# A change to a kernel

A Trainium2 kernel in raw Bass. Each change is traced through the code before it is run; then its result is given, and at the end why.

## The inputs

From the reference program:

~~~python
kernel_name = 'mk_cond_resid_d4_seqx_r4_8c9947'
~~~

The reference program's inputs, by name, type and shape:

~~~text
x: float32 [16, 256, 256]
cond_1024: float32 [16, 256]
L0_cond_position: float32 [256, 4, 2]
L0_cond_mod_w: float32 [256, 768]
L0_cond_mod_b: float32 [768]
L0_cond_w_qkv: float32 [256, 768]
L0_cond_w_out: float32 [256, 256]
L0_cond_q_norm_w: float32 [16]
L0_cond_k_norm_w: float32 [16]
L1_cond_W_f: float32 [256, 256]
L1_cond_b_f: float32 [256]
L1_cond_W_i: float32 [256, 256]
L1_cond_b_i: float32 [256]
L1_cond_W_h: float32 [256, 256]
L1_cond_b_h: float32 [256]
L2_cond_gate_w: float32 [768, 4]
L2_cond_gate_b: float32 [4]
L2_cond_time_w: float32 [256, 8]
L2_cond_time_b: float32 [8]
L2_cond_ew1: float32 [4, 256, 1024]
L2_cond_eb1: float32 [4, 1024]
L2_cond_ew2: float32 [4, 1024, 256]
L2_cond_eb2: float32 [4, 256]
L2_cond_sw1: float32 [256, 1024]
L2_cond_sb1: float32 [1024]
L2_cond_sw2: float32 [1024, 256]
L2_cond_sb2: float32 [256]
L3_cond_Wx: float32 [256, 256]
L3_cond_Wh: float32 [256, 256]
L3_cond_b: float32 [256]
~~~

## The kernel

This version passes the check below. Parts that the changes do not touch are left out, as marked.

~~~python
import concourse.bass as bass
from concourse import mybir
from contextlib import ExitStack
P = 128
B, T, D = 16, 256, 256
DC = D // P
TC = T // P
HEADS, HD = 16, 16
HP = HEADS // 2
SLOT = 64
NE, F = 4, 1024
FC = F // P
# ... lines 13 to 21 left out
def later(b):
    return not isinstance(b, int) or b > 0
PRIMED = 1
class Steps:
    def __init__(self, eng, sem, base=0):
        self.eng, self.sem, self.base, self.n, self.last = eng, sem, base, 0, None
    def op(self, ins, sem=None, value=None):
        if sem is None:
            self.n += 1
            sem, value = self.sem, self.base + self.n
        ins.then_inc(sem, 1)
        self.last = (sem, value)
    def fence(self):
        self.eng.wait_ge(*self.last)
    def link(self, ins, sem=None, value=None):
        self.op(ins, sem, value)
        self.fence()
# ... lines 39 to 53 left out
def build(nc, x_tok, x_dm, small_in, mod_w, w_qkv, w_out, w_fih, ew1, ew2, sw1, sw2, wx, wh, out):
    fp32, fp32r = mybir.dt.float32, mybir.dt.float32r
    ALU, ACT, AX = mybir.AluOpType, mybir.ActivationFunctionType, mybir.AxisListType
    hold = ExitStack()
    def sb(stack, name, shape, dt=fp32):
        return stack.enter_context(nc.sbuf_tensor(name, shape, dt))
    def ps(stack, name, shape):
        return stack.enter_context(nc.psum_tensor(name, shape, fp32))
    def sem(stack, name):
        return stack.enter_context(nc.semaphore(name))
    with hold:
        XT = sb(hold, "XT", [P, DC, B, T])
        small = sb(hold, "small", [P, SMALL_W])
        ident = sb(hold, "ident", [P, P])
        silu = sb(hold, "silu", [P, DC, B])
        eps8 = sb(hold, "eps8", [P, 1])
        later_loaded = sem(hold, "later_loaded")
        pieces_out = [sem(hold, f"pieces_out{q}") for q in range(2)]
        halves = nc.dram_tensor("weight_halves", (NE + 1, 2, P, 2, DC * F), fp32).ap()
        def vec(name, a=None, z=None):
# ... lines 74 to 83 stand in the diff
    sb, ps, sem, vec = (env[k] for k in ("sb", "ps", "sem", "vec"))
    XT, small, ident, silu, eps8 = (env[k] for k in ("XT", "small", "ident", "silu", "eps8"))
    int32 = mybir.dt.int32
    st = ExitStack()
    with st:
        xn = sb(st, "xn", [P, B, TC, D])
# ... lines 90 to 125 left out
        wparts = sb(st, "wparts", [P, 2, 2, PIECE])
# ... lines 127 to 129 left out
        small_in_s, w_in, modw_in, xT_in = (sem(st, n) for n in ("small_in_s", "w_in", "modw_in", "xT_in"))
        x_in = [sem(st, f"x_in{q}") for q in range(4)]
        pool_ready, sig_ready, mod_mm, silu_ready, dve_ready = (
            sem(st, n) for n in ("pool_ready", "sig_ready", "mod_mm", "silu_ready", "dve_ready"))
        dve_step, root_step, norm_step, act_step, pool_step = (
            sem(st, n) for n in ("dve_step", "root_step", "norm_step", "act_step", "pool_step"))
        raw_saved, ln_ready, rs_ready, v_done, mrows_done, mrows_read = (
            sem(st, n) for n in ("raw_saved", "ln_ready", "rs_ready", "v_done", "mrows_done", "mrows_read"))
        half_low = sem(st, "half_low")
        xh_ready, x_rows, hT_ready, v_ready, sq_ready, sq_used, y_ready, ya_ready = (
            sem(st, n) for n in ("xh_ready", "x_rows", "hT_ready", "v_ready", "sq_ready", "sq_used",
                                 "y_ready", "ya_ready"))
        slots_act, slots_pool, hi_ready, nm_ready, max_moved, pv_done, oraw_ready, half_projected = (
            sem(st, n) for n in ("slots_act", "slots_pool", "hi_ready", "nm_ready", "max_moved", "pv_done", "oraw_ready",
                                 "half_projected"))
        full = [sem(st, f"full{k}") for k in range(ROT_BANKS)]
        free = [sem(st, f"free{k}") for k in range(ROT_BANKS)]
        pieces_in = [sem(st, f"pieces_in{q}") for q in range(2)]
        pieces_split, piece_hi = sem(st, "pieces_split"), sem(st, "piece_hi")
# ... lines 149 to 165 left out
        def store_piece(sp, n):
            sp.wait_ge(pieces_split, n + 1)
            sp.dma_start(piece(n)[1], wparts[:, n % 2]).then_inc(env["pieces_out"][n % 2], 16)
        def split_piece(pool, n):
            pool.wait_ge(pieces_in[n % 2], 16 * (n // 2 + 1))
            if n >= 2:
                pool.wait_ge(env["pieces_out"][n % 2], 16 * (n // 2))
# ... lines 173 to 193 left out
        block = st.enter_context(nc.Block())
        @block.sync
        def _(sp):
            x_view = env["x_tok"].rearrange("b (c p) d -> p b c d", p=P)
            sp.dma_start(small[:, :], env["small_in"]).then_inc(small_in_s, 16)
            sp.dma_start(xn[:, 0:4], x_view[:, 0:4]).then_inc(x_in[0], 16)
            sp.dma_start(modw[:], env["mod_w"].rearrange("(c p) n -> p c n", p=P)).then_inc(modw_in, 16)
            sp.dma_start(wqkv[:], env["w_qkv"].rearrange("(c p) n -> p c n", p=P)).then_inc(w_in, 16)
            for q in range(1, 4):
                sp.dma_start(xn[:, 4 * q:4 * q + 4], x_view[:, 4 * q:4 * q + 4]).then_inc(x_in[q], 16)
            sp.dma_start(wout[:], env["w_out"].rearrange("(c p) n -> p c n", p=P)).then_inc(xT_in, 16)
            for c in range(DC):
                sp.dma_start(XT[:, c], env["x_dm"][c * P:(c + 1) * P]).then_inc(xT_in, 16)
            later = env["later_loaded"]
            sp.dma_start(env["wfih_sb"][:], env["w_fih"].rearrange("(c p) n -> p c n", p=P)).then_inc(later, 16)
            def one(r, par):
                if has(r, 1):
                    sp.wait_ge(mrows_read, r + 2)
                    for s in range(2):
                        row = SLOT * s + 3 * HD
                        sp.dma_start(QT[row:row + 1, 1 - par].bitcast(fp32), mT[s * HP:(s + 1) * HP, :].bitcast(fp32))\
                            .then_inc(max_moved, 16)
                for n in range(pieces_to(r - 1), pieces_to(r)):
                    store_piece(sp, n)
                    if n + 2 < PIECES:
                        load_piece(sp, n + 2)
            for n in range(2):
                load_piece(sp, n)
# ... lines 222 to 227 stand in the diff
            s.link(nc.gpsimd.memset(ident[:], 0.0))
            s.op(nc.gpsimd.affine_select(out=ident[:], in_=ident[:], compare_op=ALU.not_equal, fill=1.0, base=0,
# ... lines 230 to 243 left out
            def rotate(b):
# ... lines 245 to 259 left out
                nc.gpsimd.tensor_tensor(yav, yav, yb[:].rearrange("p t q h j -> p (t q) h j"), ALU.add).then_inc(ya_ready, 1)
# ... lines 261 to 269 left out
        def _(act):
            act.wait_ge(small_in_s, 16)
            nc.scalar.activation(sig[:].rearrange("p c b -> p (c b)"), vec("cond"), ACT.Sigmoid).then_inc(sig_ready, 1)
            nc.scalar.preload_act_table_set("natural_log_exp_and_others")
            def root(b):
# ... lines 275 to 279 left out
                nc.scalar.activation(rs[:], var[:], ACT.Ln, bias=eps6[:, 0:1], scale=1.0 / HD).then_inc(ln_ready, 1)
                act.wait_ge(ln_ready, b + 1)
                nc.scalar.activation(rs[:], rs[:], ACT.Exp, scale=-0.5).then_inc(rs_ready, 1)
            def modulate(b):
# ... lines 284 to 287 left out
                for c in range(DC):
                    i = nc.scalar.activation(hT[:, b % 3, c], pA[:, c * T:(c + 1) * T], ACT.Identity,
                                             bias=modT[:, c, bass.ds(b, 1)], scale=modT[:, DC + c, bass.ds(b, 1)])
                    s.op(i) if c == 0 else s.op(i, hT_ready, b + 1)
            def save_raw(r):
# ... lines 293 to 296 left out
                nc.scalar.copy(qkraw[:], pR[k][:]).then_inc(free[k], 1)
# ... lines 298 to 318 left out
            def more_high_parts():
                nc.scalar.copy(slots[:, :, 0, :, 2 * HD:3 * HD], ya[:, :, 0]).then_inc(slots_act, 1)
                nc.scalar.copy(slots[:, :, 1, :, HD:2 * HD], ya[:, :, 1]).then_inc(slots_act, 2)
            def save(r, quad):
                act.wait_ge(pv_done, QUADS * r + quad + 1)
                nc.scalar.copy(oraw[:, quad], pO[:, 0:T]).then_inc(oraw_ready, 1)
            def max_row(r):
# ... lines 326 to 328 left out
                nc.scalar.copy(mT[:, :], pO[0:HEADS, T:2 * T]).then_inc(mrows_read, 1)
# ... lines 330 to 336 left out
            def one(r, par):
# ... lines 338 to 365 left out
                if has(r, -1):
                    await_full(act, r, "out_rows")
                    k = bank_of("out_rows")
                    nc.scalar.copy(oT[:].rearrange("p c t -> p (c t)"), pR[k][:, 0]).then_inc(free[k], 1)
# ... lines 370 to 386 left out
        def _(dve):
# ... lines 388 to 413 left out
            nc.vector.tensor_tensor(silu[:].rearrange("p c b -> p (c b)"), sig[:].rearrange("p c b -> p (c b)"),
                                    vec("cond"), ALU.mult).then_inc(silu_ready, 1)
            dve.wait_ge(x_in[0], 16)
            token_norms(0, 4)
            def normalise(b):
                if later(b):
                    dve.wait_ge(x_rows, b)
                for t in range(TC):
                    n = TC * b + t
                    nc.vector.tensor_scalar(xh[:, t], xn[:, bass.ds(b, 1), t].rearrange("p o d -> p (o d)"),
                                            rstd[:, bass.ds(n, 1)], nmr[:, bass.ds(n, 1)], ALU.mult, ALU.add).then_inc(xh_ready, 1)
# ... lines 425 to 533 left out
        def _(pe):
# ... lines 535 to 717 left out
def recurrence(nc, env):
    fp32, ALU, ACT = (env[k] for k in ("fp32", "ALU", "ACT"))
    sb, ps, sem, vec = (env[k] for k in ("sb", "ps", "sem", "vec"))
    XT, eps8, wfih = (env[k] for k in ("XT", "eps8", "wfih_sb"))
    N = 2 * T
    UNITS = B
    st = ExitStack()
    with st:
# ... lines 726 to 731 left out
        after = sb(st, "after", [P, 2, T + 1])
# ... lines 733 to 737 left out
        constants, products, gates, summed, inverse, normed, kept, new_ready, scanned, hid_ready, added = (
            sem(st, n) for n in ("constants", "products", "gates", "summed", "inverse", "normed", "kept", "new_ready", "scanned",
                                 "hid_ready", "added"))
        i_products, f_products, log_ready, seed_ready, refined = (
            sem(st, n) for n in ("i_products", "f_products", "log_ready", "seed_ready", "refined"))
        block = st.enter_context(nc.Block())
        zeros = pz[:, 0:T]
# ... lines 745 to 750 stand in the diff
            for n in range(UNITS):
                p, u = n // 2, n % 2
                for g, done in ((1, i_products), (0, f_products), (2, products)):
                    if n >= 2:
                        if g == 1:
                            pe.wait_ge(inverse, n - 1)
                        elif g == 2:
                            pe.wait_ge(new_ready, n - 1)
                    for c in range(DC):
                        i = nc.tensor.matmul(pg[n % 2][:, g], wfih[:, c, g * D + u * P:g * D + (u + 1) * P],
                                             XT[:, c, 2 * p:2 * p + 2], start=(c == 0), stop=(c == DC - 1))
                    i.then_inc(done, 1)
        @block.scalar
        def _(act):
            def open_gates(n):
                u, q = n % 2, n % 2
                act.wait_ge(i_products, n + 1)
                if n >= 2:
                    act.wait_ge(new_ready, n - 1)
                    act.wait_ge(kept, n - 1)
                nc.scalar.activation(ig[:, q], pg[q][:, 1], ACT.Sigmoid, bias=vec("b_i", u, u + 1)).then_inc(gates, 1)
                act.wait_ge(f_products, n + 1)
                nc.scalar.activation(fg[:, q], pg[q][:, 0], ACT.Sigmoid, bias=vec("b_f", u, u + 1)).then_inc(gates, 1)
                act.wait_ge(gates, 3 * n + 1)
                nc.scalar.activation(ie[:, q], ig[:, q], ACT.Identity, bias=eps8[:, 0:1]).then_inc(gates, 1)
            def seed(n):
                q = n % 2
                act.wait_ge(summed, n + 1)
                nc.scalar.activation(pg[q][:, 1], total[:, q], ACT.Ln).then_inc(log_ready, 1)
                act.wait_ge(log_ready, n + 1)
                nc.scalar.activation(pg[q][:, 1], pg[q][:, 1], ACT.Exp, scale=-1.0).then_inc(seed_ready, 1)
                nc.scalar.preload_act_table_set("sigmoid_and_others")
            def add_eps(n):
                q = n % 2
                act.wait_ge(normed, 2 * n + 2)
                if n >= 2:
                    act.wait_ge(hid_ready, n - 1)
                nc.scalar.activation(keep[:, q], fg[:, q], ACT.Identity, bias=eps8[:, 0:1]).then_inc(kept, 1)
            for n in range(-1, UNITS):
                if n + 1 < UNITS:
                    open_gates(n + 1)
                    nc.scalar.preload_act_table_set("natural_log_exp_and_others")
                    seed(n + 1)
                if n >= 0:
                    add_eps(n)
        @block.gpsimd
        def _(pool):
            def add_gates(n):
                pool.wait_ge(gates, 3 * (n + 1))
                nc.gpsimd.tensor_tensor(total[:, n % 2], fg[:, n % 2], ie[:, n % 2], ALU.add).then_inc(summed, 1)
            def normalise(n):
                q = n % 2
                pool.wait_ge(inverse, n + 1)
                nc.gpsimd.tensor_tensor(ig[:, q], ig[:, q], inv[:, q], ALU.mult).then_inc(normed, 1)
                nc.gpsimd.tensor_tensor(fg[:, q], fg[:, q], inv[:, q], ALU.mult).then_inc(normed, 1)
            def add_to_x(n):
                p, u, q = n // 2, n % 2, n % 2
                pool.wait_ge(hid_ready, n + 1)
                pool.wait_ge(products, 2 * (p + 1))
                xv = XT[:, u, 2 * p:2 * p + 2]
                nc.gpsimd.tensor_tensor(xv, xv, start[:, q].rearrange("p (j t) -> p j t", j=2), ALU.add).then_inc(added, 1)
                pool.wait_ge(added, 2 * n + 1)
                nc.gpsimd.tensor_tensor(xv, xv, hid[:, q].rearrange("p (j t) -> p j t", j=2), ALU.add).then_inc(added, 1)
            add_gates(0)
            for n in range(UNITS):
                if n + 1 < UNITS:
                    add_gates(n + 1)
                normalise(n)
                if n > 0:
                    add_to_x(n - 1)
            add_to_x(UNITS - 1)
        @block.vector
        def _(dve):
# ... lines 824 to 826 left out
            def invert(n):
# ... lines 828 to 832 left out
                nc.vector.scalar_tensor_tensor(out=inv[:, q], in0=inv[:, q], scalar=2.0, in1=pg[q][:, 1],
                                               op0=ALU.add, op1=ALU.mult).then_inc(inverse, 1)
            def new_info(n):
# ... lines 836 to 840 left out
                nc.vector.scalar_tensor_tensor(out=pn[:], in0=pg[q][:, 2], scalar=vec("b_h", u, u + 1), in1=ig[:, q],
                                               op0=ALU.add, op1=ALU.mult).then_inc(new_ready, 1)
# ... lines 843 to 866 left out
CH = 16
NCH = T // CH
PIECE = 512
PIECES = 8 * (NE + 1)
TOP = 2
def experts(nc, env):
    fp32, fp32r, ALU, ACT, AX = (env[k] for k in ("fp32", "fp32r", "ALU", "ACT", "AX"))
    sb, ps, sem, vec = (env[k] for k in ("sb", "ps", "sem", "vec"))
# ... lines 875 to 880 stand in the diff
    with st:
        xhi = sb(st, "xhi", [P, DC, B, T], fp32r)
        xlo = sb(st, "xlo", [P, DC, B, T], fp32r)
        w1 = sb(st, "w1", [P, 2, 2, DC, F], fp32r)
        w2 = sb(st, "w2", [P, 2, 2, FC, D], fp32r)
        w_in = [[[sem(st, f"w{w}_in{h}{q}") for q in range(2)] for h in range(2)] for w in (1, 2)]
# ... lines 887 to 892 stand in the diff
                if n >= 2:
                    sp.wait_ge(up, FC * (n - 2) + hi)
                sp.dma_start(w1[:, n % 2, :, :, lo * P:hi * P].bitcast(fp32).rearrange("p v c f -> p (v c) f"),
                             src[:, 0].rearrange("o p v (c f) -> p (o v c) f", c=DC)[:, :, lo * P:hi * P]).then_inc(w_in[0][h][n % 2], 16)
                if n >= 2:
                    sp.wait_ge(down, FC * (n - 2) + hi)
                sp.dma_start(w2[:, n % 2, :, lo:hi].bitcast(fp32).rearrange("p v c d -> p v (c d)"),
                             src[:, 1, :, :, lo * D:hi * D].rearrange("o p v n -> p (o v) n")).then_inc(w_in[1][h][n % 2], 16)
        with ExitStack() as routed:
            g = sb(routed, "g", [P, RING, T])
            ghi = sb(routed, "ghi", [P, RING, T], fp32r)
# ... lines 904 to 919 stand in the diff
            chosen = sb(routed, "chosen", [P, JOBS])
# ... lines 921 to 932 stand in the diff
                sem(routed, n) for n in ("gate_in", "gate_mm", "exp_in", "exp_done", "tables", "chosen_ready", "b1_ready", "x_hi",
                                         "x_split", "biased"))
            dve_step = sem(routed, "dve_step3")
# ... lines 936 to 941 stand in the diff
                    sp.wait_ge(env["pieces_out"][q], 16 * (PIECES // 2))
                sp.wait_ge(chosen_ready, 1)
                for n in range(JOBS):
                    e = sp.value_load(which[0:1, n:n + 1], min_val=0, max_val=NE - 1)
                    load_weights(sp, n, halves[bass.ds(e, 1)], up_done, down_done)
                load_weights(sp, JOBS, halves[NE:NE + 1], up_done, down_done)
            @block.gpsimd
            def _(pool):
                nc.gpsimd.memset(ones[:], 1.0).then_inc(tables, 1)
                nc.gpsimd.memset(earlier[:], 0.0).then_inc(tables, 1)
                for e in range(NE):
                    nc.gpsimd.memset(number[:, e:e + 1], float(e)).then_inc(tables, 1)
                pool.wait_ge(tables, 2 + NE)
                for e in range(1, NE):
# ... lines 956 to 963 stand in the diff
                    act.wait_ge(up_done, t + 1)
                    if t >= RING:
                        act.wait_ge(lo_done, t - RING + 1)
                    nc.scalar.activation(g[:, t % RING], ph[t % RING][:, 0:T], ACT.Gelu_apprx_tanh, bias=b1[:, n, f:f + 1]).then_inc(gelu_done, 1)
            @block.vector
            def _(dve):
                s = Steps(dve, dve_step)
                for n, (a, z) in enumerate(SEG):
                    for c in range(DC):
                        s.op(nc.vector.reduce_sum(segs[:, n, c], XT[:, c, :, a:z], AX.X))
                s.fence()
                s.op(nc.vector.tensor_tensor(agg[:, 1], segs[:, 0], segs[:, 2], ALU.add))
                s.link(nc.vector.tensor_tensor(agg[:, 2], segs[:, 1], segs[:, 2], ALU.add))
                s.link(nc.vector.tensor_tensor(agg[:, 0], agg[:, 1], segs[:, 1], ALU.add))
                sizes = [z - a for a, z in SEG]
# ... lines 979 to 988 stand in the diff
                s.op(nc.vector.tensor_tensor(lg[:], pgate.rearrange("p (b e) -> p b e", e=NE),
                                             vec("gate_b").unsqueeze(1).broadcast_to([P, B, NE]), ALU.add))
                s.link(nc.vector.tensor_tensor(md[:], ptime.rearrange("p (b e) -> p b e", e=2 * NE),
                                               vec("time_b").unsqueeze(1).broadcast_to([P, B, 2 * NE]), ALU.add))
                s.link(nc.vector.scalar_tensor_tensor(out=lg[:], in0=md[:, :, 0:NE], scalar=1.0, in1=lg[:], op0=ALU.add, op1=ALU.mult))
                s.link(nc.vector.tensor_tensor(lg[:], lg[:], md[:, :, NE:2 * NE], ALU.add))
                s.link(nc.vector.reduce_max(red[:], lg[:], AX.X))
                nc.vector.tensor_tensor(lg[:], lg[:], red[:].unsqueeze(2).broadcast_to([P, B, NE]), ALU.subtract).then_inc(exp_in, 1)
                dve.wait_ge(exp_done, 1)
                s.link(nc.vector.reduce_sum(red[:], lg[:], AX.X))
                s.link(nc.vector.reciprocal(red[:], red[:]))
# ... lines 1000 to 1011 stand in the diff
                pairs = sel[:].rearrange("p b k e -> p (b k) e")
                products = tmp[:].rearrange("p b k e -> p (b k) e")
                s.link(nc.vector.tensor_tensor(products, pairs, number[:].unsqueeze(1).broadcast_to([P, JOBS, NE]), ALU.mult))
# ... lines 1015 to 1024 stand in the diff
                    dve.wait_ge(x_hi, b + 1)
                    nc.vector.tensor_tensor(xlo[:, :, b], xv, xhi[:, :, b].bitcast(fp32), ALU.subtract).then_inc(x_split, 1)
                split_x(0)
                def coefficients():
# ... lines 1029 to 1042 left out
                    for n in range(4):
                        for k, seen in enumerate(KEPT):
# ... lines 1045 to 1047 left out
                            for c in range(DC):
                                bias = vec("eb2", e * DC + c, e * DC + c + 1)
                                if n == 0:
                                    s.op(nc.vector.tensor_scalar(bt[:, c, :, k], we[:, :, e], bias, vec("sb2", c, c + 1), ALU.mult, ALU.add))
                                else:
                                    s.op(nc.vector.scalar_tensor_tensor(out=bt[:, c, :, k], in0=we[:, :, e], scalar=bias,
                                                                        in1=bt[:, c, :, k], op0=ALU.mult, op1=ALU.add))
                        s.fence()
# ... lines 1056 to 1061 stand in the diff
                def split_hidden(t):
                    dve.wait_ge(gelu_done, t + 1)
                    if t >= RING:
                        dve.wait_ge(down_done, t - RING + 1)
                    nc.vector.tensor_copy(ghi[:, t % RING], g[:, t % RING]).then_inc(hi_done, 1)
                    dve.wait_ge(hi_done, t + 1)
                    nc.vector.tensor_tensor(glo[:, t % RING], g[:, t % RING], ghi[:, t % RING].bitcast(fp32), ALU.subtract).then_inc(lo_done, 1)
                def add_y(n):
                    b = n // TOP
                    dve.wait_ge(down_done, FC * (n + 1))
# ... lines 1072 to 1080 left out
                work = coefficients()
# ... lines 1082 to 1090 left out
                    if f == 7 and n % TOP == 0:
                        add_biases(n // TOP)
# ... lines 1093 to 1098 stand in the diff
                    nc.tensor.matmul(pgate, ones[:], prod[:, k].rearrange("p b e -> p (b e)"), start=(k == 0), stop=(k == 3 * DC - 1))
# ... lines 1100 to 1105 stand in the diff
                    if t >= RING:
                        pe.wait_ge(gelu_done, t - RING + 1)
                    if f == 0:
                        pe.wait_ge(x_split, n // TOP + 1)
                    if f % (FC // 2) == 0:
                        pe.wait_ge(w_in[0][2 * f // FC][n % 2], 16 * (n // 2 + 1))
# ... lines 1112 to 1119 left out
                def down(t):
                    n, f = t // FC, t % FC
# ... lines 1122 to 1127 stand in the diff
                    for m in range(DC):
                        whi, wlo = (w2[:, n % 2, v, f, m * P:(m + 1) * P] for v in range(2))
                        dst = py[n % 2][:, m, 0:T]
# ... lines 1131 to 1140 left out
def shared_and_rnn(nc, env, ex):
    fp32, fp32r, ALU, ACT = (env[k] for k in ("fp32", "fp32r", "ALU", "ACT"))
    sb, ps, sem, vec = (env[k] for k in ("sb", "ps", "sem", "vec"))
    XT, out = env["XT"], env["out"]
    xhi, xlo, w1, w2, wx, wh = (ex[k] for k in ("xhi", "xlo", "w1", "w2", "wx_sb", "wh_sb"))
    N = B * CH
    BUF = TOP * B % 2
    QD = 4
    QW = P // QD
# ... lines 1150 to 1164 stand in the diff
        py = ps(st, "pys", [P, DC, 512])
        pr = [ps(st, f"pr{q}", [P, 512]) for q in range(2)]
        steps = [t[:, 0:DC * QW] for t in pr]
        bias_tile = sb(st, "bias_tile", [P, DC * QW])
        bias_rows, bias_kept, bias_set = (sem(st, n) for n in ("bias_rows", "bias_kept", "bias_set"))
        zeroed, row1_set, h_ready, step_done, pre_ready, half_added, x_ready = (
            sem(st, n) for n in ("zeroed", "row1_set", "h_ready", "step_done", "pre_ready", "half_added", "x_ready"))
        up_ok, gelu_ok, hi_ok, lo_ok, down_ok = (sem(st, n) for n in ("up_ok", "gelu_ok", "hi_ok", "lo_ok", "down_ok"))
        staged_done, out_done = ([sem(st, f"{n}{s}") for s in range(2)] for n in ("staged_done", "out_done"))
        block = st.enter_context(nc.Block())
        def quad(w, j):
            return w.rearrange("p (k q) -> p k q", q=P)[:, :, QW * j:QW * (j + 1)]
# ... lines 1177 to 1183 stand in the diff
            return at
# ... lines 1185 to 1195 stand in the diff
                splits_in[k + 1 if k >= 0 else k].append((c, f))
            k = down_step(c)
# ... lines 1198 to 1201 left out
        def _(pe):
# ... lines 1203 to 1217 left out
                        nc.tensor.matmul(dst[QW * j:QW * (j + 1)], xc[:, s, k, at:at + 2].rearrange("p t b -> p (t b)"), quad(wx[:, k], j),
                                         start=False, stop=False, skip_group_check=True)
# ... lines 1220 to 1226 stand in the diff
                            nc.tensor.matmul(dst, whi, xhi[:, k][xs], start=(k == 0), stop=False)
                            yield
# ... lines 1229 to 1231 left out
                            if k == DC - 1:
                                i.then_inc(up_ok, 1)
# ... lines 1234 to 1241 stand in the diff
                            whi, wlo = (w2[:, BUF, v, f, m * P:(m + 1) * P] for v in range(2))
                            dst = py[:, m, 0:N]
# ... lines 1244 to 1247 left out
                            i = nc.tensor.matmul(dst, wlo, hi, start=False, stop=(f == FC - 1))
                            if m == DC - 1:
# ... lines 1250 to 1263 stand in the diff
                dst = half_pair.rearrange("p (k q) -> p k q", q=QW)
# ... lines 1265 to 1272 stand in the diff
                if k % 2 == 0 and k // 2 + 1 < PAIRS:
                    drive(k // 2 + 1)
                for _ in range(quota(k)):
                    next(work, None)
        @block.scalar
        def _(act):
            def recur(k):
                q, s, at = k // CH // 2, k // CH % 2, k % CH
                act.wait_ge(pre_ready, k + 1)
                if at == 0:
                    act.wait_ge(staged_done[s], 2 * PRIMED + 2 * q)
                nc.scalar.activation(hs[:, s, at, :, half(at + 1)], preT[:, k % 2].rearrange("p (c b) -> p c b", c=DC)[:, :, half(k)],
                                     ACT.Tanh).then_inc(h_ready, 1)
            for k in range(-1, T):
# ... lines 1287 to 1300 stand in the diff
                dve.wait_ge(bias_kept, 1)
                for p in range(2):
                    nc.vector.tensor_copy(steps[p], bias_tile[:]).then_inc(bias_set, 1)
            def recur(k):
                dve.wait_ge(step_done, k + 1)
                nc.vector.transpose(preT[:, k % 2], steps[k // 2 % 2]).then_inc(pre_ready, 1)
                if k % 2 == 1 and k // 2 + 2 < PAIRS:
# ... lines 1308 to 1343 stand in the diff
                for e in range(2):
                    nc.gpsimd.tensor_tensor(staged[:, s, e::2], xc[:, s, :, e::2].rearrange("p c t b -> p t c b"),
                                            hs[:, s, e::2, :, half(e + 1)], ALU.add).then_inc(staged_done[s], 1)
            with pool.Fori(0, NCH // 2) as i:
                stage(i, 0)
                stage(i, 1)
        @block.sync
        def _(sp):
            for s in range(2):
                sp.sem_inc(staged_done[s], 2 * PRIMED)
                sp.sem_inc(out_done[s], 16 * PRIMED)
            for signal in (gelu_ok, lo_ok, down_ok):
                sp.sem_inc(signal, RING)
            def send(q, s):
                sp.wait_ge(staged_done[s], 2 * PRIMED + 2 * q + 2)
                sp.dma_start(out[bass.ds(2 * q + s, 1)].rearrange("o p n -> p (o n)"), staged[:, s].rearrange("p t c b -> p (t c b)"))\
                    .then_inc(out_done[s], 16)
            with sp.Fori(0, NCH // 2) as i:
                send(i, 0)
                send(i, 1)
            for s in range(2):
                sp.wait_ge(out_done[s], 16 * PRIMED + 16 * (NCH // 2))
# ... lines 1366 to 1406 left out
~~~

## The check

Each version is built for the chip and then run in the instruction-level simulator with its race detector on. The run must end, and the outputs must be finite and agree with the reference within bounds. A version can fail by a data race, a semaphore race, a deadlock, NaN or inf, wrong values, a read of memory that it has not written, or a refusal by the build. The simulator fills memory that was never written with NaN and refuses most reads of bytes that still belong to an earlier tile. The race detector takes semaphore waits and drains, with what follows from them, as order. Queue order serves between TensorE's matmuls and transposes, except in the row-tile case below; on another engine it does not order a compute instruction's write after an earlier compute instruction's read, whatever the distance. It also counts as data races, when nothing orders them, two engines on one PSUM bank and 32-partition quadrant, reads included; two matmuls from different row tiles of one tiling mode into one bank and quadrant; and two Pool instructions in which different Q7 cores both read or both write the same 16 partitions, the cores being counted from each operand's start partition. A wait on an engine's compute instruction covers its earlier compute instructions. Most reads of SBUF or PSUM bytes last written under another tensor's name are refused, padding included.

## Change 1, to the kernel above

~~~diff
--- before.py
+++ after.py
@@ -74,10 +74,12 @@
             at = SMALL_AT[name]
             width = dict(SMALL)[name]
             return small[:, at + (a or 0):at + (width if z is None else z)]
-        with ExitStack() as early:
-            wfih_sb = sb(early, "wfih_sb", [P, DC, 3 * D])
-            attention(nc, locals())
-            recurrence(nc, locals())
+        wfih_sb = sb(hold, "wfih_sb", [P, DC, 3 * D])
+        shared_in = sem(hold, "shared_in")
+        attention(nc, locals())
+        raw1 = sb(hold, "raw1", [P, DC, F])
+        raw2 = sb(hold, "raw2", [P, FC, D])
+        recurrence(nc, locals())
         experts(nc, locals())
 def attention(nc, env):
     fp32, fp32r, ALU, ACT, AX = (env[k] for k in ("fp32", "fp32r", "ALU", "ACT", "AX"))
@@ -222,6 +224,8 @@
             for r in ROUNDS:
                 one(r, r % 2)
             sp.wait_ge(max_moved, 32 * B)
+            for q in range(2):
+                sp.wait_ge(env["pieces_out"][q], 16 * (PIECES // 2))
         @block.gpsimd
         def _(pool):
             s = Steps(pool, pool_step)
@@ -745,6 +749,10 @@
         h0 = vec("cond").rearrange("p (c b) -> p c b", c=DC)
         def half(v, j):
             return v[:, j * T:(j + 1) * T]
+        @block.sync
+        def _(sp):
+            sp.dma_start(env["raw1"][:], env["sw1"].rearrange("(c p) n -> p c n", p=P)).then_inc(env["shared_in"], 16)
+            sp.dma_start(env["raw2"][:], env["sw2"].rearrange("(c p) n -> p c n", p=P)).then_inc(env["shared_in"], 16)
         @block.tensor
         def _(pe):
             pe.wait_ge(env["later_loaded"], 16)
@@ -875,6 +883,7 @@
     XT, silu, halves = (env[k] for k in ("XT", "silu", "halves"))
     int32 = mybir.dt.int32
     JOBS = TOP * B
+    EARLY = 6
     TICKS = JOBS * FC
     RING = 4
     st = ExitStack()
@@ -887,6 +896,9 @@
         wx_sb = sb(st, "wx_sb", [P, DC, D])
         wh_sb = sb(st, "wh_sb", [P, DC, D])
         wxh_in = sem(st, "wxh_in")
+        raw1, raw2 = env["raw1"], env["raw2"]
+        y0 = raw1[:, :, 0:T]
+        up_first, gelu_first, down_first, y_kept = (sem(st, n) for n in ("up_first", "gelu_first", "down_first", "y_kept"))
         def load_weights(sp, n, src, up, down):
             for h in range(2):
                 lo, hi = h * FC // 2, (h + 1) * FC // 2
@@ -904,16 +916,16 @@
             glo = sb(routed, "glo", [P, RING, T], fp32r)
             segs = sb(routed, "segs", [P, 3, DC, B])
             agg = sb(routed, "agg", [P, 3, DC, B])
-            prod = sb(routed, "prod", [P, 3 * DC, B, NE])
-            prod2 = sb(routed, "prod2", [P, DC, B, 2 * NE])
+            prod = wx_sb[:].rearrange("p c n -> p (c n)")[:, 0:3 * DC * B * NE].rearrange("p (k b e) -> p k b e", k=3 * DC, b=B)
+            prod2 = wh_sb[:].rearrange("p c n -> p (c n)")[:, 0:DC * B * 2 * NE].rearrange("p (k b e) -> p k b e", k=DC, b=B)
             ones = sb(routed, "ones", [P, P])
             earlier = sb(routed, "earlier", [P, NE, NE])
             number = sb(routed, "number", [P, NE])
             lg = sb(routed, "lg", [P, B, NE])
             md = sb(routed, "md", [P, B, 2 * NE])
             red = sb(routed, "red", [P, B])
-            gt = sb(routed, "gt", [P, B, NE, NE])
-            eq = sb(routed, "eq", [P, B, NE, NE])
+            room = env["wfih_sb"][:].rearrange("p c n -> p (c n)")
+            gt, eq = (room[:, a:a + B * NE * NE].rearrange("p (b e o) -> p b e o", b=B, e=NE) for a in (0, B * NE * NE))
             rank = sb(routed, "rank", [P, B, NE])
             sel = sb(routed, "sel", [P, B, TOP, NE])
             tmp = sb(routed, "tmp", [P, B, TOP, NE])
@@ -921,12 +933,12 @@
             which = sb(routed, "which", [P, JOBS], int32)
             we = sb(routed, "we", [P, B, NE])
             cw = sb(routed, "cw", [P, 3, JOBS])
-            prod3 = sb(routed, "prod3", [P, JOBS, FC, NE])
+            prod3 = room[:, 2 * B * NE * NE:2 * B * NE * NE + JOBS * FC * NE].rearrange("p (n f e) -> p n f e", n=JOBS, f=FC)
             b1 = sb(routed, "b1", [P, JOBS, FC])
             bt = sb(routed, "bt", [P, DC, B, 3])
             ph = [ps(routed, f"ph{q}", [P, 512]) for q in range(RING)]
             py = [ps(routed, f"py{q}", [P, DC, 512]) for q in range(2)]
-            pgate, ptime = ph[0][:, 0:B * NE], ph[1][:, 0:B * 2 * NE]
+            pgate, ptime = py[1][:, 0, 0:B * NE], py[1][:, 1, 0:B * 2 * NE]
             up_done, gelu_done, hi_done, lo_done, down_done, y_added, y_part = (sem(routed, n) for n in (
                 "up_done", "gelu_done", "hi_done", "lo_done", "down_done", "y_added", "y_part"))
             gate_in, gate_mm, exp_in, exp_done, tables, chosen_ready, b1_ready, x_hi, x_split, biased = (
@@ -936,6 +948,7 @@
             block = routed.enter_context(nc.Block())
             @block.sync
             def _(sp):
+                sp.wait_ge(gate_mm, 1)
                 for dst, src in ((wx_sb, "wx"), (wh_sb, "wh")):
                     sp.dma_start(dst[:], env[src].rearrange("(c p) n -> p c n", p=P)).then_inc(wxh_in, 16)
                 for q in range(2):
@@ -956,8 +969,21 @@
                     nc.gpsimd.memset(earlier[:, e, 0:e], 1.0).then_inc(tables, 1)
             @block.scalar
             def _(act):
+                def first_gelu(f):
+                    act.wait_ge(up_first, f + 1)
+                    if f >= RING:
+                        act.wait_ge(down_first, f - RING + 1)
+                    nc.scalar.activation(g[:, f % RING], ph[f % RING][:, 0:T], ACT.Gelu_apprx_tanh,
+                                         bias=vec("sb1", f, f + 1)).then_inc(gelu_first, 1)
+                for f in range(EARLY):
+                    first_gelu(f)
+                nc.scalar.preload_act_table_set("natural_log_exp_and_others")
                 act.wait_ge(exp_in, 1)
                 nc.scalar.activation(lg[:], lg[:], ACT.Exp).then_inc(exp_done, 1)
+                for f in range(EARLY, FC):
+                    first_gelu(f)
+                act.wait_ge(down_first, FC)
+                nc.scalar.copy(y0, py[0][:, :, 0:T]).then_inc(y_kept, 1)
                 act.wait_ge(b1_ready, 1)
                 for t in range(TICKS):
                     n, f = t // FC, t % FC
@@ -979,10 +1005,10 @@
                 for n, count in enumerate((T, sizes[0] + sizes[2], sizes[1] + sizes[2])):
                     s.op(nc.vector.tensor_scalar(agg[:, n], agg[:, n], 1.0 / count, None, ALU.mult))
                 s.fence()
-                s.op(nc.vector.tensor_tensor(prod[:], agg[:].rearrange("p n c b -> p (n c) b").unsqueeze(3).broadcast_to([P, 3 * DC, B, NE]),
+                s.op(nc.vector.tensor_tensor(prod, agg[:].rearrange("p n c b -> p (n c) b").unsqueeze(3).broadcast_to([P, 3 * DC, B, NE]),
                                              vec("gate_w").rearrange("p (k e) -> p k e", e=NE).unsqueeze(2).broadcast_to([P, 3 * DC, B, NE]),
                                              ALU.mult))
-                nc.vector.tensor_tensor(prod2[:], silu[:].unsqueeze(3).broadcast_to([P, DC, B, 2 * NE]),
+                nc.vector.tensor_tensor(prod2, silu[:].unsqueeze(3).broadcast_to([P, DC, B, 2 * NE]),
                                         vec("time_w").rearrange("p (k e) -> p k e", e=2 * NE).unsqueeze(2).broadcast_to([P, DC, B, 2 * NE]),
                                         ALU.mult).then_inc(gate_in, 1)
                 dve.wait_ge(gate_mm, 1)
@@ -1000,12 +1026,12 @@
                 s.link(nc.vector.tensor_tensor(lg[:], lg[:], red[:].unsqueeze(2).broadcast_to([P, B, NE]), ALU.mult))
                 mine = lg[:].unsqueeze(3).broadcast_to([P, B, NE, NE])
                 other = lg[:].unsqueeze(2).broadcast_to([P, B, NE, NE])
-                s.op(nc.vector.tensor_tensor(gt[:], other, mine, ALU.is_gt))
-                s.link(nc.vector.tensor_tensor(eq[:], other, mine, ALU.is_equal))
+                s.op(nc.vector.tensor_tensor(gt, other, mine, ALU.is_gt))
+                s.link(nc.vector.tensor_tensor(eq, other, mine, ALU.is_equal))
                 dve.wait_ge(tables, 5 + NE)
-                s.link(nc.vector.tensor_tensor(eq[:], eq[:], earlier[:].unsqueeze(1).broadcast_to([P, B, NE, NE]), ALU.mult))
-                s.link(nc.vector.tensor_tensor(gt[:], gt[:], eq[:], ALU.add))
-                s.link(nc.vector.reduce_sum(rank[:], gt[:], AX.X))
+                s.link(nc.vector.tensor_tensor(eq, eq, earlier[:].unsqueeze(1).broadcast_to([P, B, NE, NE]), ALU.mult))
+                s.link(nc.vector.tensor_tensor(gt, gt, eq, ALU.add))
+                s.link(nc.vector.reduce_sum(rank[:], gt, AX.X))
                 s.op(nc.vector.tensor_scalar(sel[:, :, 0], rank[:], 0.5, None, ALU.is_lt))
                 s.link(nc.vector.tensor_scalar(we[:], rank[:], 1.5, None, ALU.is_lt))
                 s.link(nc.vector.tensor_tensor(sel[:, :, 1], we[:], sel[:, :, 0], ALU.subtract))
@@ -1015,10 +1041,10 @@
                 s.link(nc.vector.reduce_sum(chosen[:], products, AX.X))
                 nc.vector.tensor_copy(which[:], chosen[:]).then_inc(chosen_ready, 1)
                 s.op(nc.vector.tensor_tensor(
-                    prod3[:], pairs.unsqueeze(2).broadcast_to([P, JOBS, FC, NE]),
+                    prod3, pairs.unsqueeze(2).broadcast_to([P, JOBS, FC, NE]),
                     vec("eb1").rearrange("p (e f) -> p f e", f=FC).unsqueeze(1).broadcast_to([P, JOBS, FC, NE]), ALU.mult))
                 s.fence()
-                nc.vector.reduce_sum(b1[:], prod3[:], AX.X).then_inc(b1_ready, 1)
+                nc.vector.reduce_sum(b1[:], prod3, AX.X).then_inc(b1_ready, 1)
                 def split_x(b):
                     xv = XT[:, :, b]
                     nc.vector.tensor_copy(xhi[:, :, b], xv).then_inc(x_hi, 1)
@@ -1056,6 +1082,7 @@
                         yield
                 def add_biases(b):
                     dve.wait_ge(x_split, b + 1)
+                    dve.wait_ge(up_first, FC)
                     for k, (a, z) in enumerate(SEG):
                         nc.vector.tensor_tensor(XT[:, :, b, a:z], XT[:, :, b, a:z],
                                                 bt[:, :, b, k:k + 1].broadcast_to([P, DC, z - a]), ALU.add).then_inc(biased, 1)
@@ -1093,6 +1120,24 @@
                 add_y(JOBS - 1)
             @block.tensor
             def _(pe):
+                def first_up(f):
+                    if f >= RING:
+                        pe.wait_ge(gelu_first, f - RING + 1)
+                    for k in range(DC):
+                        i = nc.tensor.matmul(ph[f % RING][:, 0:T], raw1[:, k, f * P:(f + 1) * P], XT[:, k, :, 0:CH],
+                                             start=(k == 0), stop=(k == DC - 1))
+                    i.then_inc(up_first, 1)
+                def first_down(f):
+                    pe.wait_ge(gelu_first, f + 1)
+                    for m in range(DC):
+                        i = nc.tensor.matmul(py[0][:, m, 0:T], raw2[:, f, m * P:(m + 1) * P], g[:, f % RING],
+                                             start=(f == 0), stop=(f == FC - 1))
+                    i.then_inc(down_first, 1)
+                pe.wait_ge(env["shared_in"], 32)
+                for f in range(EARLY):
+                    first_up(f)
+                    if f >= EARLY - 2:
+                        first_down(f - EARLY + 2)
                 pe.wait_ge(gate_in, 1)
                 pe.wait_ge(tables, 1)
                 for k in range(3 * DC):
@@ -1100,6 +1145,10 @@
                 for k in range(DC):
                     i = nc.tensor.matmul(ptime, ones[:], prod2[:, k].rearrange("p b e -> p (b e)"), start=(k == 0), stop=(k == DC - 1))
                 i.then_inc(gate_mm, 1)
+                for f in range(2, FC):
+                    if EARLY + f - 2 < FC:
+                        first_up(EARLY + f - 2)
+                    first_down(f)
                 pe.wait_ge(exp_in, 1)
                 def up(t):
                     n, f = t // FC, t % FC
@@ -1122,6 +1171,8 @@
                     pe.wait_ge(lo_done, t + 1)
                     if f % (FC // 2) == 0:
                         pe.wait_ge(w_in[1][2 * f // FC][n % 2], 16 * (n // 2 + 1))
+                    if t == 0:
+                        pe.wait_ge(y_kept, 1)
                     if f == 0 and n >= 2:
                         pe.wait_ge(y_added, n - 1)
                     hi, lo = ghi[:, t % RING], glo[:, t % RING]
@@ -1150,15 +1201,15 @@
     RING = 3
     PAIRS = T // 2
     ITEMS = 6
-    AHEAD, EXTRA, EXTRA_STEPS = 14, 2, 8
+    AHEAD, EXTRA, EXTRA_STEPS = 14, 3, 10
     st = ExitStack()
     with st:
         hs = sb(st, "hs", [P, 2, CH, DC, 2 * B])
         preT = sb(st, "preT", [P, 2, DC * 2 * B])
         xc = sb(st, "xc", [P, 2, DC, CH, B])
-        staged = sb(st, "staged", [P, 2, CH, DC, B])
+        staged = ex["raw1"][:, :, 2 * N:4 * N].rearrange("p s (t c b) -> p s t c b", t=CH, c=DC)
         row1 = sb(st, "row1", [P, 2 * B])
-        g = sb(st, "gs", [P, RING, N])
+        g = ex["raw2"][:, 0:RING]
         ghi = sb(st, "ghis", [P, RING, N], fp32r)
         glo = sb(st, "glos", [P, RING, N], fp32r)
         ph = [ps(st, f"phs{q}", [P, 512]) for q in range(RING)]
@@ -1177,7 +1228,7 @@
         FFN = 2 * ITEMS * FC
         def step_of(end):
             at = -1
-            taken = FFN + AHEAD
+            taken = AHEAD
             while taken < end:
                 at += 1
                 taken += quota(at)
@@ -1185,11 +1236,11 @@
         def quota(k):
             return (5 if k % 2 == 0 else 7) + (EXTRA if k < EXTRA_STEPS else 0)
         def up_step(c, f):
-            return step_of(FFN * c + (ITEMS * (f + 1) if f < 3 else 2 * ITEMS * f - ITEMS))
+            return step_of(FFN * (c - 1) + (ITEMS * (f + 1) if f < 3 else 2 * ITEMS * f - ITEMS))
         def down_step(c):
-            return step_of(FFN * (c + 1))
+            return step_of(FFN * c)
         gelus_in, splits_in, adds_in = ({k: [] for k in range(-1, T)} for _ in range(3))
-        for c in range(NCH):
+        for c in range(1, NCH):
             for f in range(FC):
                 k = up_step(c, f)
                 gelus_in[k].append((c, f))
@@ -1220,7 +1271,7 @@
             def ffn(c, xs):
                 for n in range(FC + 2):
                     if n < FC:
-                        pe.wait_ge(gelu_ok, FC * c + n + 1)
+                        pe.wait_ge(gelu_ok, FC * (c - 1) + n + 1)
                         for k in range(DC):
                             whi, wlo = (w1[:, BUF, v, k, n * P:(n + 1) * P] for v in range(2))
                             dst = ph[n % RING][:, 0:N]
@@ -1234,8 +1285,8 @@
                             yield
                     if n >= 2:
                         f = n - 2
-                        pe.wait_ge(lo_ok, FC * c + f + RING + 1)
-                        if f == 0 and later(c):
+                        pe.wait_ge(lo_ok, FC * (c - 1) + f + RING + 1)
+                        if f == 0:
                             pe.wait_ge(x_ready, c)
                         hi, lo = ghi[:, f % RING], glo[:, f % RING]
                         for m in range(DC):
@@ -1250,14 +1301,14 @@
                                 i.then_inc(down_ok, 1)
                             yield
             def all_ffn():
-                for c in range(NCH):
+                for c in range(1, NCH):
                     yield from ffn(c, (slice(None), slice(0, B), slice(CH * c, CH * (c + 1))))
             pe.wait_ge(ex["wxh_in"], 32)
             for w in range(2):
                 for h in range(2):
                     pe.wait_ge(ex["w_in"][w][h][BUF], 16 * (TOP * B // 2 + 1))
             work = all_ffn()
-            for _ in range(FFN):
+            for _ in range(AHEAD):
                 next(work, None)
             pe.wait_ge(row1_set, 1)
             for half_pair in steps:
@@ -1265,8 +1316,6 @@
                 for j in range(QD):
                     i = nc.tensor.matmul(dst[QW * j:QW * (j + 1)], row1[:], quad(vec("rnn_b_row"), j), start=True, stop=True, skip_group_check=True)
                 i.then_inc(bias_rows, 1)
-            for _ in range(AHEAD):
-                next(work, None)
             drive(0)
             for k in range(T):
                 recur(k)
@@ -1287,14 +1336,14 @@
                 if k >= 0:
                     recur(k)
                 for c, f in gelus_in[k]:
-                    act.wait_ge(up_ok, FC * c + f + 1)
-                    act.wait_ge(lo_ok, FC * c + f + 1)
+                    act.wait_ge(up_ok, FC * (c - 1) + f + 1)
+                    act.wait_ge(lo_ok, FC * (c - 1) + f + 1)
                     nc.scalar.activation(g[:, f % RING], ph[f % RING][:, 0:N], ACT.Gelu_apprx_tanh,
                                          bias=vec("sb1", f, f + 1)).then_inc(gelu_ok, 1)
         @block.vector
         def _(dve):
             def bias_of_state():
-                dve.wait_ge(zeroed, 1)
+                dve.wait_ge(zeroed, 2)
                 nc.vector.tensor_copy(hs[:, 1, CH - 1, :, half(0)], vec("cond").rearrange("p (c b) -> p c b", c=DC)).then_inc(h_ready, 1)
                 dve.wait_ge(bias_rows, 2)
                 nc.vector.tensor_copy(bias_tile[:], steps[1]).then_inc(bias_kept, 1)
@@ -1308,36 +1357,37 @@
                     dve.wait_ge(pre_ready, k + 1)
                     nc.vector.tensor_copy(steps[k // 2 % 2], bias_tile[:]).then_inc(bias_set, 1)
             def split(c, f):
-                dve.wait_ge(gelu_ok, FC * c + f + RING + 1)
-                dve.wait_ge(down_ok, FC * c + f + 1)
+                dve.wait_ge(gelu_ok, FC * (c - 1) + f + RING + 1)
+                dve.wait_ge(down_ok, FC * (c - 1) + f + 1)
                 nc.vector.tensor_copy(ghi[:, f % RING], g[:, f % RING]).then_inc(hi_ok, 1)
-                dve.wait_ge(hi_ok, FC * c + f + 1)
+                dve.wait_ge(hi_ok, FC * (c - 1) + f + 1)
                 nc.vector.tensor_tensor(glo[:, f % RING], g[:, f % RING], ghi[:, f % RING].bitcast(fp32), ALU.subtract).then_inc(lo_ok, 1)
             def add_x(c):
                 s = c % 2
-                dve.wait_ge(down_ok, FC * (c + 1) + RING)
+                if c > 0:
+                    dve.wait_ge(down_ok, FC * c + RING)
                 dve.wait_ge(staged_done[s], 2 * PRIMED + 2 * (c // 2))
                 for m in range(DC):
+                    y = py[:, m, 0:N] if c > 0 else ex["y0"][:, m, :]
                     i = nc.vector.tensor_tensor(xc[:, s, m].rearrange("p t b -> p b t"), XT[:, m, :, CH * c:CH * (c + 1)],
-                                                py[:, m, 0:N].rearrange("p (b t) -> p b t", b=B), ALU.add)
+                                                y.rearrange("p (b t) -> p b t", b=B), ALU.add)
                     i.then_inc(half_added if m == 0 else x_ready, 1)
             for k in range(-1, T):
                 if k >= 0:
                     recur(k)
                 for c in adds_in[k]:
-                    if k >= 0:
-                        add_x(c)
+                    add_x(c)
+                if k < 0:
+                    add_x(0)
+                    bias_of_state()
                 for c, f in splits_in[k]:
                     split(c, f)
-                    if (c, f) == (0, FC - 1):
-                        add_x(0)
-                        bias_of_state()
         @block.gpsimd
         def _(pool):
+            nc.gpsimd.memset(row1[:], 0.0).then_inc(zeroed, 1)
+            pool.wait_ge(zeroed, 1)
+            nc.gpsimd.memset(row1[0:1, :], 1.0).then_inc(row1_set, 1)
             nc.gpsimd.memset(hs[:], 0.0).then_inc(zeroed, 1)
-            nc.gpsimd.memset(row1[:], 0.0).then_inc(zeroed, 1)
-            pool.wait_ge(zeroed, 2)
-            nc.gpsimd.memset(row1[0:1, :], 1.0).then_inc(row1_set, 1)
             def stage(q, s):
                 pool.wait_ge(h_ready, CH * (2 * q + s + 1) + 1)
                 pool.wait_ge(out_done[s], 16 * PRIMED + 16 * q)
~~~

### Trace

1. The hunks, in order.
- `build`: `wfih_sb` moves to `hold`; new `shared_in`; `raw1` [P,2,1024] and `raw2` [P,8,256] are allocated after `attention`.
- Attention sync: final waits on `pieces_out[q]`.
- `recurrence`: new sync stream loads `raw1`, `raw2`.
- `EARLY = 6`; `y0` = `raw1[:, :, 0:256]`; semaphores `up_first`, `gelu_first`, `down_first`, `y_kept`.
- `prod`, `prod2` become views of `wx_sb`, `wh_sb`; `gt`, `eq`, `prod3` views of `wfih_sb`.
- `pgate`, `ptime` move to the two banks of `py[1]`.
- Experts sync: `gate_mm` wait before the `wx`/`wh` loads.
- ScalarE: `first_gelu` 0..7 into `g` ring, copy `py[0]` to `y0`.
- VectorE: view syntax; `add_biases` waits `up_first >= 8`.
- TensorE: `first_up`, `first_down` into `ph` ring and `py[0]`; `down(0)` waits `y_kept`.
- `shared_and_rnn`: `EXTRA`, `staged` in `raw1`, `g` in `raw2`, schedule and waits shifted to `c - 1`, `add_x(0)` reads `y0`, `zeroed` order changed.

2. Space. Bytes per partition held in `experts`: `XT`, `xhi`, `xlo`, `w1`, `w2` at 32768 each give 163840; `wx_sb`, `wh_sb` 4096; newly held `wfih_sb` 6144, `raw1` and `raw2` 16384. The routed scope loses `prod` 1536, `prod2` 1024, `gt`/`eq` 2048, `prod3` 4096, and keeps `g`, `ghi`, `glo` at 12288. That is 202752 before the small tiles. Printed small ones add about 5.5 KiB, near 208400 against about 212,800. `SMALL_W` is left out, so the total cannot be formed.

3. Views. `room` has 1536 columns: `gt` 0:256, `eq` 256:512, `prod3` 512:1536, an exact fit. `prod` takes 384 of 512 columns, `prod2` 256 of 512. Each is written by VectorE before being read. Do the `wx`/`wh` loads overwrite `prod` while TensorE reads it? `sp.wait_ge(gate_mm, 1)` follows the last gate matmul, and the Trainium skill (TensorE: Matmul & The Clock Gate) states that matmuls complete in program order. Closed.

4. `raw1`/`raw2` reuse attention's bytes. The stores that read `wparts` are awaited by the new `pieces_out` waits in attention. TensorE reads after `pe.wait_ge(env["shared_in"], 32)`, the full count of both DMAs. Whether the block end orders the rest is not printed.

5. Early feed-forward, TensorE order: U0 U1 U2 U3 U4 D0 U5 D1, gate matmuls, U6 D2 U7 D3 D4..D7. ScalarE order: G0..G5, Exp, G6, G7, copy. U4 waits `gelu_first >= 1` (G0 has read `ph[0]`). G4 waits `up_first >= 5` and `down_first >= 1` (D0 has read `g[:,0]`). G5 needs D1, issued before the gate. G6 waits D2, G7 waits D3; both need only G2, G3. Exp needs `exp_in`, which needs `gate_mm`, and the gate matmuls sit after D1, which needs only G1. U6 needs G2, U7 needs G3. D6 needs G6, which follows Exp, already reachable. No cycle appears.

6. PSUM in `experts`: 4 + 4 banks, unchanged. D0 writes `py[0][:, m]` with `start=(f == 0)`, one bank per m. The gate's starts go to `py[1]` banks, so the open groups keep their bits. Operands are fp32 on both sides, the moving one [128,16,16] with 256 columns. `down(0)` waits `y_kept`. For `py[1]`, TensorE's `pe.wait_ge(exp_in, 1)` follows VectorE's reads of `pgate`, `ptime`. `up(0..3)` rewrites `ph[0..3]`, last read by G4..G7, and D7 waited `gelu_first >= 8` earlier on TensorE. All closed.

7. Neighbours on ScalarE. The `y0` copy overwrites `raw1` columns 0:256, read by U0, U1; `down_first >= 8` covers those earlier matmuls. The main gelu at t=0..3 writes `g`, last read by D4..D7 (covered by the same wait) and last written by G4..G7, ordered through D7's wait. `add_biases` writes `XT` only after `up_first >= 8`. The other writer of `XT`, `add_y`, is left out; it waits `down_done`, from matmuls after U7. The early path reads `XT` before any update, as `xhi`/`xlo` did.

8. Values. `XT[:, k, :, 0:CH]` gives (b t) order, the order `add_x` applies with `"p (b t) -> p b t"`. `y0[:, m, :]` has N = 256 columns. `staged` uses `raw1` columns 512:1024, 512 = 16·2·16 elements, disjoint from `y0`. `g` is `raw2[:, 0:3]`, [P,3,256]. Both keep their own tensor names.

9. Semaphore counts in `shared_and_rnn`, with `gelu_ok`, `lo_ok`, `down_ok` primed to 3. Global index j = 8(c−1)+f. Up j waits `gelu_ok >= j+1`, meaning j−2 gelus done. Slots are `f % 3`. At c=2, f=0 (j=8, slot 0) gelus j ≤ 5 are done, while slot 0 was last used by f=6 (j=6). Is that gap closed? In `ffn(1)`, n=8 and n=9 run downs f=6, 7 first, waiting `lo_ok >= 10`, `11`, which follow splits and gelus 6, 7. TensorE is thus ordered. For ScalarE, gelu j=8 waits `up_ok >= 9`, an up issued after those waits, so split 6's read of `g[:,0]` is ordered too. Split j=8 waits `gelu_ok >= 12`, following up 8, after down f=7 of chunk 1. `add_x(c)` waits `down_ok >= 8c+3`: c=1 gives 11, all 8 downs; c=15 gives 123 = 3+120. Down f=0 of chunk c waits `x_ready >= c`: for c >= 2, `add_x(c-1)` has read `py`.

10. Schedule. FFN = 96 items, AHEAD = 14, quotas 8,10 for k<10, then 5,7. Cumulative: k=0 22, k=1 32, k=3 50, k=5 68, k=7 86, k=9 104, then 12 per pair. `up_step(1,f)` ends 6, 12, 18, 30: steps −1, −1, 0, 1. The first 14 items are ups 0, 1 and part of up 2, waiting `gelu_ok >= 3`, met by priming. The bias matmuls follow. `down_step(1)` = 96 → k=9; c=2: 192 → k=25 (104+84 = 188 at k=23, 193 at k=24, so k=24 on recount). Chunk 2's first pair, 16, is driven at k=30. c=15: 1440 → 104+1332 = 1436 at k=231, so k=232; pair 120 is driven at k=238. The margin is six steps throughout. `add_x(2)` waits `staged_done[0] >= 4`, stage(0,0), needing `h_ready >= 17`, reached at k=15. The lines filling `adds_in` are left out.

11. Step −1 on VectorE: `add_x(0)` (waits `staged_done >= 2`, primed), `bias_of_state`, then the splits. `bias_rows >= 2` comes after TensorE's 14 items, which need no VectorE work. Item 19 onward (down 0) needs split 0, placed at k=−1 after `bias_of_state`; that needs no later TensorE work. No cycle.

12. `zeroed`. Pool: memset `row1` (1), `pool.wait_ge(zeroed, 1)`, memset row 0, memset `hs` (2). The second increment is issued after the wait on the same engine, so only the first can meet it. VectorE's `zeroed >= 2` needs both, so `hs` is zeroed before its copy. The two unsynchronised memsets touch different tensors, both starting at partition 0.

13. Weighing. No printed line yields a certain fault. The possible ones are the SBUF total of step 2, which depends on `small`, and the left-out waits in `drive` and `adds_in`. The riskiest new access is the reload of `wx_sb`/`wh_sb` over `prod`/`prod2`, closed by `sp.wait_ge(gate_mm, 1)`, followed by the reuse of `py[0]`, closed by `pe.wait_ge(y_kept, 1)`. The forecast is a pass.

Verdict before the run: it passes the check (chance of passing: 66 in 100).

### Result

The version passed the check.

## Why change 1 passed

A near version failed with a data race:

~~~text
RaceCondition: Single-core race (core 0)
WRITE(segs) without proper synchronization with prior op READ(wparts) that updates pieces_out0 to 320, but this WRITE only waited on pieces_out0 >= 304. The prior op is SDMA packets on HWDGE queue of SP (qSPDynamicHW) engines 0,1,2,3,4,5,6,7,8,9,10,11,12,13,14,15 (#121 on engine 0).
Prior Instruction I-268 :  SP DMACopy wait:S[pieces_split]>=39 out=[dt.float32@weight_halves_set+4719616:[[2048, 256], [1, 1], [1, 512]]] in=[dt.float32@wparts_set:[[2048, 128], [512, 2], [1, 512]]] queue=qSPDynamicHW mode=Copy oob_is_err=True cce_op=AluOpType.bypass single_packet=False ant_dge_precooked=False  update:S[pieces_out0]+=16
[cut]
~~~

From that version to this one:

~~~diff
--- before.py
+++ after.py
@@ -225,4 +225,6 @@
                 one(r, r % 2)
             sp.wait_ge(max_moved, 32 * B)
+            for q in range(2):
+                sp.wait_ge(env["pieces_out"][q], 16 * (PIECES // 2))
         @block.gpsimd
         def _(pool):
@@ -959,6 +961,4 @@
             @block.gpsimd
             def _(pool):
-                for q in range(2):
-                    pool.wait_ge(env["pieces_out"][q], 16 * (PIECES // 2))
                 nc.gpsimd.memset(ones[:], 1.0).then_inc(tables, 1)
                 nc.gpsimd.memset(earlier[:], 0.0).then_inc(tables, 1)
~~~

The weakest place is the SBUF that attention releases while its last stores of `wparts` may still be reading it. `store_piece` adds 16 to `pieces_out[n % 2]` per piece. With PIECES = 8·5 = 40, each semaphore ends at 16·20 = 320. The message names a write to `segs` on those bytes, ordered only behind `pieces_out0 >= 304` (19 stores). The unordered read is I-268, which waits `pieces_split >= 39`, so it is piece 38, the last even one.

The rule comes from the code, the message and the Trainium skill (DMA: Bandwidth & Descriptors): a DMA is known to be done once its semaphore has the full increment, and a lower count of that semaphore does not show it.

The near version had these waits on GpSimd in `experts`, ahead of the memsets. VectorE's first `reduce_sum(segs[:, n, c], ...)` waits on nothing from GpSimd, so it was uncovered. The SP wait in `experts` does not cover it either. This version puts `sp.wait_ge(env["pieces_out"][q], 16 * (PIECES // 2))` at the end of attention's sync stream. It is likely the block end that carries that order to every later engine.

The kernel before the change had the same `segs` writes. They were likely protected by placement: the added allocations (`raw1`, `raw2`, held `wfih_sb`) shift `segs` onto `wparts`.

On a chip. No chip run of this version is shown, and a pass in the simulator leaves that open.

The trace in hindsight. Step 4 came nearest: it named the `wparts` stores and the new `pieces_out` waits. It framed the reuse around `raw1`/`raw2`, while the message shows `segs` as the tensor landing there. Step 13 ranked the `gate_mm` and `y_kept` waits as riskiest instead.

Two steps hold a false number, and neither bears on the result. Step 2 undercounts the printed small tiles: the routed ones come to 5776 bytes and `ident`, `silu`, `eps8` add 644, about 6.3 KiB, so the total is near 209200. Step 10's margin is not six steps throughout: for chunk 1, `down_step(1)` is k=9 and pair 8 is driven at k=14, a margin of five. Step 10's k=25 was corrected to 24 in place.

Resting on left-out lines: step 2 (`SMALL_W`), step 4 (block end), step 7 (`add_y` body), steps 10 and 11 (`adds_in`). The result settles that the build fits and that the simulator finds these paths ordered and free of deadlock.

To carry over. When a change adds or moves SBUF allocations around a scope that ends with DMA stores in flight, check that each store's semaphore is awaited to its final count before the scope ends, not on one engine of a later block. Any later tile may land on those bytes.
